# A change to a kernel

A Trainium2 kernel in raw Bass for eight cores. Each change is traced through the code before it is run; then its result is given, and at the end why.

## The inputs

From the reference program:

~~~python
kernel_name = 'mk_prb_d1_jaxref_4096_2d658f'
~~~

The reference program's inputs, by name, type and shape, before any split over the cores:

~~~text
L0_attn_x: float32 [1, 8192, 4096]
L0_attn_Wq: float32 [4096, 4096]
L0_attn_Wk: float32 [128, 4096]
L0_attn_Wv: float32 [128, 4096]
L0_attn_Wo: float32 [4096, 4096]
L0_ffn_gate_q: int32 [4096, 11008]
L0_ffn_gate_s: float32 [32, 11008]
L0_ffn_up_q: int32 [4096, 11008]
L0_ffn_up_s: float32 [32, 11008]
L0_ffn_down_q: int32 [11008, 4096]
L0_ffn_down_s: float32 [86, 4096]
~~~

## The kernel

This version passes the check below.

~~~python
import contextlib
import math
import numpy as np
import ml_dtypes
import concourse.bass as bass
import concourse.mybir as mybir
from concourse.bass_utils import run_bass_kernel_spmd
F32 = mybir.dt.float32
BF16 = mybir.dt.bfloat16
I32 = mybir.dt.int32
I16 = mybir.dt.int16
AF = mybir.ActivationFunctionType
ALU = mybir.AluOpType
NCORE = 8
S = 8192
D = 4096
NH = 32
DH = 128
NJ = 32
TOWN = 1024
THALO = 1536
NIC = 86
NHS = 8
NTC = 8
SCALE = 1.0 / math.sqrt(DH)
EPS = 1e-5
BF16NP = ml_dtypes.bfloat16
ENGS = ("sync", "gpsimd", "tensor", "vector", "scalar")
NYA = 32
NYB = 32
NYC = NIC - NYA - NYB
_kept = iter(range(NYA + NYB))
_streamed = iter(range(NYA + NYB, NIC))
ORD = [next(_streamed) if n % 4 == 3 or n == NIC - 1 else next(_kept)
       for n in range(NIC)]
FEAT = (32 * np.arange(128)[None, :] + np.arange(NJ)[:, None]).reshape(-1)
SEG = [0] * 42 + [1] * 42 + [2] * 2
def _hidden_rows():
    rows = np.zeros((NIC, 128), np.int64)
    group = np.zeros((3, 128), np.int64)
    group[:, 0:86] = np.arange(86)
    m = np.arange(42)
    group[0, 86:], group[1, 86:] = 2 * m, 2 * m + 1
    group[2, 86:] = np.where(m < 21, 84, 85)
    for n, ic in enumerate(ORD):
        rows[ic, 0:86] = 128 * np.arange(86) + n
        if n < 84:
            rows[ic, 86:] = 128 * group[SEG[n], 86:] + 86 + n % 42
        else:
            rows[ic, 86:] = 128 * group[2, 86:] + 86 + 2 * (m % 21) + n - 84
    return rows, group
QBLK = [(0, 1), (0, 2), (0, 3), (1, 4), (2, 4), (3, 4)]
SGROUPS = [
    [(0, 0, 256), (1, 0, 256), (2, 0, 512), (3, 0, 512)],
    [(4, 0, 768), (5, 0, 768)],
    [(6, 256, 768), (7, 256, 768)],
    [(8, 512, 512), (9, 512, 512), (10, 768, 256), (11, 768, 256)],
]
VW = 130
class Sem:
    def __init__(self, stack, nc, name):
        self.h = stack.enter_context(nc.semaphore(name))
        self.v = 0
class Prog:
    def __init__(self):
        self.items = {e: [] for e in ENGS}
        self.passed = {e: {} for e in ENGS}
    def op(self, eng, emit, waits=(), sem=None, n=1):
        need = []
        for s, v in waits:
            if v > self.passed[eng].get(s, 0):
                self.passed[eng][s] = v
                need.append((s.h, v))
        tok = None
        if sem is not None:
            sem.v += n
            tok = (sem, sem.v)
        self.items[eng].append((need, emit, sem, n))
        return tok
    def run(self, nc):
        def replay(obj, recs):
            for need, emit, sem, n in recs:
                for h, v in need:
                    obj.wait_ge(h, v)
                ins = emit(obj)
                if sem is not None:
                    ins.then_inc(sem.h, n)
        with nc.Block() as blk:
            for e in ENGS:
                recs = self.items[e]
                if recs:
                    (blk.sync if e == "sync" else
                     blk.gpsimd if e == "gpsimd" else
                     blk.tensor if e == "tensor" else
                     blk.vector if e == "vector" else
                     blk.scalar)(lambda obj, recs=recs: replay(obj, recs))
def build_nc():
    nc = bass.Bass("TRN2", target_bir_lowering=False)
    def din(name, shape, dt):
        return nc.dram_tensor(name, shape, dt, kind="ExternalInput").ap()
    t_xs = din("xs", [12, 128, D], F32)
    t_wk = din("wkt", [128, D], F32)
    t_wv = din("wvt", [128, D], F32)
    t_wq = din("wqt", [NH, 128, D], F32)
    t_wo = din("wot", [NHS, 128, NJ * 512], F32)
    t_gq = din("gqt", [NIC, 128, D], I32)
    t_uq = din("uqt", [NIC, 128, D], I32)
    t_dq = din("dqt", [NHS, 128, NIC * 512], I32)
    t_su = din("sut", [22, 128, 1024], F32)
    t_sdn = din("sdt", [NHS, 3, 128, 512], F32)
    t_c1 = din("c1", [128, 2 * TOWN + 32], BF16)
    t_c2 = din("c2", [128, 2 * 512 + 24], BF16)
    t_ident = din("ident", [128, 128], BF16)
    t_y = nc.dram_tensor("y", [NTC, 128, D], F32, kind="ExternalOutput").ap()
    t_xa = nc.dram_tensor("xa", [NTC, 128, D], F32, kind="Internal").ap()
    t_ysp = nc.dram_tensor("ysp", [NIC - NYA, 128, TOWN], BF16,
                           kind="Internal").ap()
    BASE = 16512
    A_WR = BASE
    A_XNT = A_WR + 32768
    A_R1 = A_XNT + 65536
    A_R2 = A_R1 + 65536
    def sb(name, shape, dt, off):
        return nc.alloc_sbuf_tensor_at(name, shape, dt, offset=off)
    wr = [sb(f"wr{i}", [128, 2048], BF16, A_WR + 4096 * i) for i in range(8)]
    xnt = sb("xnt", [128, NJ * TOWN], BF16, A_XNT)
    yb = sb("yb", [128, NYB * TOWN], BF16, A_XNT)
    NXS = 4
    xst = [sb(f"xst{i}", [128, D], F32, A_R1 + 16384 * i)
           for i in range(NXS)]
    xnb = [sb(f"xnb{i}", [128, D], BF16, A_R1 + 16384 * i)
           for i in range(NXS)]
    at = sb("at", [128, NH * TOWN], BF16, A_R1)
    ya = sb("ya", [128, NYA * TOWN], BF16, A_R1)
    o = A_R2
    c1 = sb("c1_sb", [128, 2 * TOWN + 32], BF16, o); o += 4160
    cosq, sinq = c1[:, 0:TOWN], c1[:, TOWN:2 * TOWN]
    blend = c1[:, 2 * TOWN:2 * TOWN + 32].bitcast(F32)
    ident = sb("ident_sb", [128, 128], BF16, o); o += 256
    krt = sb("krt", [128, THALO], BF16, o); o += 3072
    vaug = sb("vaug", [128, 12 * VW], BF16, o); o += 3136
    A_QR = o
    qr = [sb(f"qr{i}", [128, TOWN], BF16, o + 2048 * i) for i in range(3)]
    o += 6144
    rt1 = sb("rt1", [128, 512], F32, o); o += 2048
    rt2 = sb("rt2", [128, 512], F32, o); o += 2048
    rs = [sb(f"rs{i}", [128, 6], F32, o + 32 * i) for i in range(2)]; o += 64
    dd = [sb(f"dd{i}", [128, 4], F32, o + 32 * i) for i in range(2)]; o += 64
    rc = [sb(f"rc{i}", [128, 4], F32, o + 32 * i) for i in range(2)]; o += 64
    ww = [sb(f"ww{i}", [128, 4], F32, o + 32 * i) for i in range(2)]; o += 64
    w12 = [sb(f"w12{i}", [128, 2], F32, o + 32 * i) for i in range(2)]
    o += 64
    ct = [sb(f"ct{i}", [128, 128], F32, o + 512 * i) for i in range(2)]
    o += 1024
    ac = [sb(f"ac{i}", [128, 256], BF16, o + 512 * i) for i in range(2)]
    o += 1024
    A_PT = o
    pt = [sb(f"pt{i}", [128, 6144], BF16, o + 12288 * i) for i in range(2)]
    o += 24576
    assert o <= 229344
    p = A_PT
    xnth = [sb("xnth0", [128, NJ * 256], BF16, p),
            sb("xnth1", [128, NJ * 256], BF16, A_R1)]
    p += 16384
    vt = sb("vt", [128, 512], BF16, p); p += 1024
    c2 = sb("c2_sb", [128, 2 * 512 + 24], BF16, p); p += 2112
    cosh, sinh, vm = c2[:, 0:512], c2[:, 512:1024], c2[:, 1024:1048]
    epst = sb("epst", [128, 1], F32, p); p += 32
    bst = [sb(f"bst{i}", [128, 48], F32, p + 192 * i) for i in range(2)]
    p += 384
    mv = [sb(f"mv{i}", [128, 2], F32, p + 32 * i) for i in range(2)]; p += 64
    sd = [sb(f"sd{i}", [128, 1], F32, p + 32 * i) for i in range(2)]; p += 64
    rstd = [sb(f"rstd{i}", [128, 1], F32, p + 32 * i) for i in range(2)]
    p += 64
    nmr = [sb(f"nmr{i}", [128, 1], F32, p + 32 * i) for i in range(2)]
    p += 64
    assert p <= A_PT + 24576
    NXO = 8
    xo = [sb(f"xo{i}", [128, 512], F32,
             A_PT + 2048 * i if i < 6 else A_QR + 2048 * (i - 6))
          for i in range(NXO)]
    su = [sb(f"su{i}", [128, 1024], F32, A_R2 + 4096 * i) for i in range(2)]
    f = A_QR + 4096
    sdn = [sb(f"sdn{i}", [128, 512], F32, f + 2048 * i) for i in range(3)]
    f += 2048 * 3
    assert A_R2 + 8192 + 2048 <= A_QR and f + 2048 <= A_PT
    NYT = 3
    f2 = A_PT + 12288
    sg = [sb(f"sg{i}", [128, TOWN], F32, f2 + 4096 * i) for i in range(2)]
    f2 += 8192
    yt = [sb(f"yt{i}", [128, TOWN], BF16,
             f2 + 2048 * i if i < 2 else f) for i in range(NYT)]
    assert f2 + 4096 <= A_PT + 24576
    NYR = 7
    yc = [sb(f"yc{i}", [128, TOWN], BF16,
             A_R2 + 8192 if i == 0 else
             A_R2 + 2048 * (i - 1) if i < 5 else
             A_PT + 12288 + 2048 * (i - 5)) for i in range(NYR)]
    st = contextlib.ExitStack()
    with st:
        ps = st.enter_context(nc.psum_tensor("ps", [128, 4096], F32))
        def bank(i):
            return ps[:, i * 512:(i + 1) * 512]
        def bankbf(i):
            return bank(i).bitcast(BF16)
        def sem(name):
            return Sem(st, nc, name)
        s_pe, s_dve, s_act = sem("s_pe"), sem("s_dve"), sem("s_act")
        s_x = [sem(f"s_x{i}") for i in range(NXS)]
        s_c1 = sem("s_c1")
        s_c2 = sem("s_c2")
        s_id = sem("s_id")
        s_xp = [sem(f"s_xp{i}") for i in range(3)]
        s_w = [sem(f"s_w{i}") for i in range(8)]
        s_su = [sem(f"s_su{i}") for i in range(2)]
        s_sd = [sem(f"s_sd{i}") for i in range(3)]
        s_xo = [sem(f"s_xo{i}") for i in range(NXO)]
        s_yt = [sem(f"s_yt{i}") for i in range(NYT)]
        s_yb = [sem(f"s_yb{i}") for i in range(4)]
        s_yc = [sem(f"s_yc{i}") for i in range(NYR)]
        P = Prog()
        def pe(emit, waits=(), inc=True):
            return P.op("tensor", emit, waits, s_pe if inc else None)
        def dve(emit, waits=()):
            return P.op("vector", emit, waits, s_dve)
        def act(emit, waits=()):
            return P.op("scalar", emit, waits, s_act)
        def dma(eng, out, in_, waits, sm):
            return P.op(eng, lambda e: e.dma_start(out, in_), waits, sm, 16)
        bank_free = [[] for _ in range(8)]
        halves = []
        for src in (t_wk, t_wv):
            halves += [(src[:, c:c + 2048], 2048) for c in (0, 2048)]
        for h in range(NH):
            halves += [(t_wq[h][:, c:c + 2048], 2048)
                       for c in (0, 2048)]
        H_Q = 4
        H_O = len(halves)
        for hs in range(NHS):
            halves += [(t_wo[hs][:, c:c + 2048], 2048)
                       for c in range(0, NJ * 512, 2048)]
        H_G = len(halves)
        for ic in range(NIC):
            for src in (t_gq, t_uq):
                halves += [(src[ic][:, c:c + 2048], 2048)
                           for c in (0, 2048)]
        H_D = len(halves)
        for hs in range(NHS):
            for i0 in range(0, NIC, 4):
                n = 512 * min(4, NIC - i0)
                halves.append((t_dq[hs][:, i0 * 512:i0 * 512 + n], n))
        NHALF = len(halves)
        NPH = (NIC + 3) // 4
        w_landed = {}
        w_ready = {}
        su_landed = {}
        sd_landed = {}
        def w_load(i, waits=()):
            src, n = halves[i]
            sl = i % 8
            dst = wr[sl][:, 0:n]
            if i >= H_G:
                dst = dst.bitcast(I16)
            w_landed[i] = dma("gpsimd", dst, src, waits, s_w[sl])
            if i < H_G:
                w_ready[i] = w_landed[i]
        def w_release(i, tok):
            if i + 8 < NHALF:
                w_load(i + 8, [tok])
        NG = 22
        def su_load(g, waits):
            if g < NG:
                su_landed[g] = dma("sync", su[g % 2][:, :], t_su[g], waits,
                                   s_su[g % 2])
        def sd_load(hs, seg, waits):
            if hs < NHS:
                sd_landed[(hs, seg)] = dma("sync", sdn[seg][:, :],
                                           t_sdn[hs, seg], waits, s_sd[seg])
        def dq_op(w, scale, waits):
            n, c = w.shape[-1], scale.shape[-1]
            w3 = w.rearrange("p (a c) -> p a c", c=c)
            s3 = scale.unsqueeze(1).broadcast_to([128, n // c, c])
            return dve(lambda v: v.scalar_tensor_tensor(
                w3, w.bitcast(I16).rearrange("p (a c) -> p a c", c=c), -8.0,
                s3, ALU.add, ALU.mult), waits)
        def dequant(i):
            if i < H_G or i >= NHALF or i in w_ready:
                return
            n = halves[i][1]
            w = wr[i % 8]
            if i < H_D:
                ic, which = (i - H_G) // 4, (i - H_G) // 2 % 2
                g, c = ic // 4, which * 512 + ic % 4 * 128
                w_ready[i] = dq_op(w[:, 0:n], su[g % 2][:, c:c + 128],
                                   [w_landed[i], su_landed[g]])
                if (i - H_G) % 16 == 15:
                    su_load(g + 2, [w_ready[i]])
                return
            hs, q = (i - H_D) // NPH, (i - H_D) % NPH
            for seg in range(3):
                ps_ = [p for p in range(4 * q, 4 * q + n // 512)
                       if SEG[p] == seg]
                if not ps_:
                    continue
                a, b = ps_[0] - 4 * q, ps_[-1] + 1 - 4 * q
                w_ready[i] = dq_op(w[:, a * 512:b * 512], sdn[seg][:, :],
                                   [w_landed[i], sd_landed[(hs, seg)]])
                if ps_[-1] == NIC - 1 or SEG[ps_[-1] + 1] != seg:
                    sd_load(hs + 1, seg, [w_ready[i]])
        XORD = [2, 3, 4, 5, 6, 7, 8, 9, 0, 1, 10, 11]
        x_landed = {}
        x_norm = {}
        def x_load(n):
            if n == 0:
                x_piece[:] = [dma("sync", xst[0][:, c * 1024:(c + 1) * 1024],
                                  t_xs[XORD[0]][:, c * 1024:(c + 1) * 1024],
                                  [], s_x[0] if c == 3 else s_xp[c])
                              for c in range(4)]
                x_landed[0] = x_piece[3]
                return
            waits = [x_tr[n - NXS]] if n >= NXS else []
            x_landed[n] = dma("sync", xst[n % NXS][:, :], t_xs[XORD[n]],
                              waits, s_x[n % NXS])
        x_piece = []
        id_landed = dma("scalar", ident[:, :], t_ident, [], s_id)
        for n in range(NXS):
            x_load(n)
        epst_set = dve(lambda v: v.memset(epst[:, :], EPS))
        xt_i = 0
        xt_evac = {}
        def tr_bank():
            nonlocal xt_i
            xt_i += 1
            return 4 + xt_i % 4
        def x_stats(n, between=()):
            x, p2 = xst[n % NXS], n % 2
            between = dict(between)
            for c in range(8):
                t = dve(lambda v, c=c: v.bn_stats(
                    bst[p2][:, c * 6:(c + 1) * 6],
                    x[:, c * 512:(c + 1) * 512]),
                    [x_piece[c // 2] if n == 0 else x_landed[n]])
                if c in between:
                    between[c]()
            x_stat[n] = dve(lambda v: v.bn_aggr(mv[p2][:, :], bst[p2][:, :]),
                            [t])
        x_stat = {}
        x_half = {}
        x_scale = {}
        def x_root(n):
            p2 = n % 2
            x_sd[n] = act(lambda s: s.activation(
                sd[p2][:, :], mv[p2][:, 1:2], AF.Sqrt, bias=epst[:, :],
                scale=1.0), [x_stat[n], epst_set])
        x_sd = {}
        def x_rstd(n):
            p2 = n % 2
            t = dve(lambda v: v.reciprocal(rstd[p2][:, :], sd[p2][:, :]),
                    [x_sd[n]])
            x_scale[n] = dve(lambda v: v.scalar_tensor_tensor(
                nmr[p2][:, :], mv[p2][:, 0:1], -1.0, rstd[p2][:, :],
                ALU.mult, ALU.mult), [t])
        def x_normal(n):
            x, p2 = xst[n % NXS], n % 2
            w = D // 2 if n in (0, 11) else D
            for c in range(0, D, w):
                x_norm[n] = act(lambda s, c=c: s.activation(
                    xnb[n % NXS][:, c:c + w], x[:, c:c + w], AF.Identity,
                    bias=nmr[p2][:, :], scale=rstd[p2][:, :]),
                    [x_scale[n]] + ([x_norm[n]] if c else []))
                x_half[(n, c // 2048)] = x_norm[n]
        def x_turn(n):
            for jb in range(4):
                b = tr_bank()
                def tr(t, jb=jb, b=b):
                    for k in range(8):
                        j = jb * 8 + k
                        ins = t.transpose(
                            bankbf(b)[:, k * 128:(k + 1) * 128],
                            xnb[n % NXS][:, j * 128:(j + 1) * 128],
                            ident[:, :])
                    return ins
                t_tr = pe(tr, [x_half.get((n, jb // 2), x_norm[n]),
                               id_landed] + bank_free[b])
                turned[(n, jb)] = b, t_tr
            x_tr[n] = t_tr
            if n + NXS < 12:
                x_load(n + NXS)
        turned = {}
        def x_copy(n, eng, *jbs):
            ti = XORD[n]
            if 2 <= ti < 10:
                dst, w, off = xnt, TOWN, (ti - 2) * 128
            else:
                dst, w, off = xnth[ti // 10], 256, (ti % 2) * 128
            d3 = dst[:, :].rearrange("p (j t) -> p j t", t=w)
            for jb in jbs:
                b, t_tr = turned[(n, jb)]
                oap = d3[:, jb * 8:(jb + 1) * 8, off:off + 128]
                iap = bankbf(b).rearrange("p (j t) -> p j t", t=128)
                if eng is act:
                    ev = act(lambda s, oap=oap, iap=iap: s.activation(
                        oap, iap, AF.Copy, bias=0.0, scale=1.0), [t_tr])
                else:
                    ev = dve(lambda v, oap=oap, iap=iap: v.tensor_copy(
                        oap, iap), [t_tr])
                bank_free[b] = [ev]
                xt_evac.setdefault(n, []).append(ev)
        x_tr = {}
        rt_free = []
        def rope_steps(dst, src, cos, sin, waits, done):
            n = src.shape[-1]
            dve(lambda v: v.tensor_tensor(rt1[:, 0:n], src, cos, ALU.mult),
                waits + rt_free)
            dve(lambda v: v.tensor_tensor(rt2[64:128, 0:n], src[0:64, :],
                                          sin[0:64, :], ALU.mult))
            yield
            t_src = dve(lambda v: v.tensor_tensor(
                rt2[0:64, 0:n], src[64:128, :], sin[64:128, :], ALU.mult))
            t = dve(lambda v: v.tensor_tensor(dst, rt1[:, 0:n], rt2[:, 0:n],
                                              ALU.add), [t_src])
            rt_free[:] = [t]
            done(t_src, t)
        k_ready = {}
        v_ready = []
        def kv_half(rhs, n, which, half, waits=(), b=None, c0=0):
            b = 2 + which if b is None else b
            i = 2 * which + half
            def mm(t):
                for j in range(half * 16, half * 16 + 16):
                    ins = t.matmul(
                        bank(b)[:, c0:c0 + n],
                        wr[i][:, (j % 16) * 128:(j % 16 + 1) * 128],
                        rhs(j), start=(j == 0), stop=(j == NJ - 1))
                return ins
            return pe(mm, list(waits) + [w_ready[i]]
                      + (bank_free[b] if half == 0 else []), inc=half == 1)
        def k_finish(t_k, n, kcol, cos, sin, c_landed, b=2):
            def done(t_src, t):
                bank_free[b] = [t_src]
                for kc in range(kcol // 128, (kcol + n) // 128):
                    k_ready[kc] = t
            return rope_steps(krt[:, kcol:kcol + n], bank(b)[:, 0:n], cos,
                              sin, [t_k, c_landed], done)
        def v_copy(t_v, n, b=3):
            nonlocal vt_full
            vt_full = act(lambda s: s.activation(
                vt[:, 0:n], bank(b)[:, 0:n], AF.Copy, bias=0.0, scale=1.0),
                [t_v] + v_tr)
            bank_free[b] = [vt_full]
        vt_full = None
        v_tr = []
        def v_finish(n, kcol):
            b = tr_bank()
            def vtr(te):
                for k in range(n // 128):
                    ins = te.transpose(bankbf(b)[:, k * 128:(k + 1) * 128],
                                       vt[:, k * 128:(k + 1) * 128],
                                       ident[:, :])
                return ins
            t_tr = pe(vtr, [vt_full] + bank_free[b])
            v_tr[:] = [t_tr]
            k0 = kcol // 128
            ev = act(lambda s: s.activation(
                vaug[:, :].rearrange("p (k n) -> p k n", n=VW)[
                    :, k0:k0 + n // 128, 0:128],
                bankbf(b)[:, 0:n].rearrange("p (k n) -> p k n", n=128),
                AF.Copy, bias=0.0, scale=1.0), [t_tr])
            bank_free[b] = [ev]
            v_ready.append(ev)
        q_tok = {}
        rope_tok = {}
        def q_part(h, g):
            ts, half = g // 2, g % 2
            i = H_Q + 2 * h + half
            def mm(t):
                for k in range(16):
                    j = half * 16 + k
                    ins = t.matmul(
                        bank(ts)[:, :], wr[i % 8][:, k * 128:(k + 1) * 128],
                        xnt[:, j * TOWN + ts * 512:j * TOWN + ts * 512 + 512],
                        start=(j == 0), stop=(j == NJ - 1))
                return ins
            t = pe(mm, [w_ready[i]] + xnt_ready[ts]
                   + (bank_free[ts] if half == 0 else []))
            if ts == 1:
                w_release(i, t)
            if half == 1:
                q_tok[(h, ts)] = t
        def q_rope(h, ts, part):
            c = ts * 512 + part * 256
            waits = [q_tok[(h, ts)], c1_landed]
            if (h - 3, 3) in sc_tok:
                waits.append(sc_tok[(h - 3, 3)])
            def done(t_src, t):
                bank_free[ts] = [t_src]
                rope_tok[(h, 2 * ts + part)] = t
            yield from rope_steps(
                qr[h % 3][:, c:c + 256],
                bank(ts)[:, part * 256:part * 256 + 256],
                cosq[:, c:c + 256], sinq[:, c:c + 256], waits, done)
        sc_tok = {}
        xnt_ready = {0: [], 1: []}
        def evacuated(n):
            return xt_evac[n]
        def own(ts):
            return lambda j: xnt[:, j * TOWN + ts * 512:
                                 j * TOWN + ts * 512 + 512]
        def halo(side):
            return lambda j: xnth[side][:, j * 256:j * 256 + 256]
        def rest(*steps):
            for st_ in steps:
                for _ in st_:
                    pass
        def kv_pair(which, pair, waits=()):
            c = pair * 256
            rhs = lambda j: xnt[:, j * TOWN + c:j * TOWN + c + 256]
            kv_half(rhs, 256, which, 0, waits, c0=c)
            return kv_half(rhs, 256, which, 1, c0=c)
        def step(n, at2=None, at4=None, at6=None):
            def scale():
                x_rstd(n - 1)
                x_normal(n - 1)
            def bank0():
                x_copy(n - 2, dve, 0)
            between = {1: scale, 2: at2, 3: bank0 if n in (6, 7, 8) else None,
                       4: at4, 6: at6}
            x_stats(n, {c: f for c, f in between.items() if f is not None})
            x_root(n)
            x_turn(n - 1)
            x_copy(n - 1, act, *((1, 2, 3) if n < 8 else (0, 1, 2, 3)))
        def both(r):
            return lambda: next(r, None), lambda: next(r, None)
        w_load(0, [x_landed[2]])
        w_load(1, [x_landed[2]])
        w_load(2, [x_landed[3]])
        w_load(3, [x_landed[3]])
        x_stats(0)
        x_root(0)
        x_rstd(0)
        x_normal(0)
        c1_landed = dma("scalar", c1[:, :], t_c1, [], s_c1)
        c2_landed = dma("scalar", c2[:, :], t_c2, [], s_c2)
        for n in (1, 2, 3):
            x_stats(n)
            x_root(n)
            x_turn(n - 1)
            x_copy(n - 1, dve, 0)
            x_rstd(n)
            x_normal(n)
            x_copy(n - 1, act, 1, 2, 3)
        kv_pair(0, 0, evacuated(1))
        x_turn(3)
        x_stats(4, {3: lambda: x_copy(3, dve, 0)})
        x_copy(3, act, 1, 2, 3)
        x_root(4)
        kv_pair(1, 0)
        xnt_ready[0] = evacuated(3)
        t_k = kv_pair(0, 1, xnt_ready[0])
        step(5)
        w_load(4, [x_landed[5]])
        w_load(5, [x_landed[5]])
        t_v = kv_pair(1, 1)
        step(6)
        rope = k_finish(t_k, 512, 256, cosq[:, 0:512], sinq[:, 0:512],
                        c1_landed)
        step(7, None, *both(rope))
        rest(rope)
        q_part(0, 0)
        v_copy(t_v, 512)
        step(8)
        w_load(6, [x_landed[10]])
        w_load(7, [x_landed[10]])
        v_finish(512, 256)
        q_part(0, 1)
        rope = q_rope(0, 0, 0)
        step(9, None, *both(rope))
        rest(rope)
        xnt_ready[1] = evacuated(7)
        kv_half(own(1), 512, 0, 0, xnt_ready[1])
        t_k = kv_half(own(1), 512, 0, 1)
        rope = q_rope(0, 0, 1)
        step(10, None, *both(rope))
        rest(rope)
        kv_half(own(1), 512, 1, 0)
        t_v = kv_half(own(1), 512, 1, 1)
        rope = k_finish(t_k, 512, 768, cosq[:, 512:1024],
                        sinq[:, 512:1024], c1_landed)
        step(11, None, *both(rope))
        x_rstd(11)
        x_normal(11)
        rest(rope)
        v_copy(t_v, 512)
        kv_half(halo(0), 256, 0, 0, evacuated(9))
        t_k = kv_half(halo(0), 256, 0, 1)
        v_finish(512, 768)
        x_turn(11)
        x_copy(11, act, 1, 3)
        x_copy(11, dve, 0, 2)
        kv_half(halo(0), 256, 1, 0)
        t_v = kv_half(halo(0), 256, 1, 1)
        v_copy(t_v, 256)
        pt_free = {0: [t_v], 1: []}
        rest(k_finish(t_k, 256, 0, cosh[:, 0:256], sinh[:, 0:256],
                      c2_landed))
        q_part(0, 2)
        v_finish(256, 0)
        q_part(0, 3)
        rest(q_rope(0, 1, 0), q_rope(0, 1, 1))
        v_ready.append(dve(lambda v: v.tensor_copy(
            vaug[:, :].rearrange("p (k n) -> p k n", n=VW)[:, :, 128:130],
            vm.rearrange("p (k n) -> p k n", n=2)), [c2_landed]))
        PTOFF = []
        c0 = 0
        for grp in SGROUPS:
            for kc, q0, n in grp:
                PTOFF.append((c0, q0))
                c0 += n
        sg_tok = {}
        av_tok = {}
        comb = {}
        at_ready = {}
        def scores(h, g):
            def mm(t):
                col = 0
                for kc, q0, n in SGROUPS[g]:
                    d0 = 0
                    while d0 < n:
                        m = min(n - d0, 512 - (col + d0) % 512)
                        ins = t.matmul(
                            ps[:, 1024 + col + d0:1024 + col + d0 + m],
                            krt[:, kc * 128:(kc + 1) * 128],
                            qr[h % 3][:, q0 + d0:q0 + d0 + m],
                            start=True, stop=True)
                        d0 += m
                    col += n
                return ins
            last_q = max(q0 + n for _, q0, n in SGROUPS[g])
            t = pe(mm, [rope_tok[(h, p)] for p in range(last_q // 256)]
                   + [k_ready[kc] for kc, _, _ in SGROUPS[g]]
                   + bank_free[2] + bank_free[3] + bank_free[4])
            sc_tok[(h, g)] = t
            if g == 0 and h >= 2:
                pt_free[h % 2] = [av_tok[(h - 2, 3)]]
            t = act(lambda s: s.activation(
                pt[h % 2][:, g * 1536:(g + 1) * 1536], ps[:, 1024:2560],
                AF.Sigmoid, bias=0.0, scale=SCALE), [t] + pt_free[h % 2])
            sg_tok[(h, g)] = t
            for b in (2, 3, 4):
                bank_free[b] = [t]
        def av(h, b, between):
            def mm(t):
                for qi in range(2):
                    qc = 2 * b + qi
                    for part in range(3):
                        for k2 in range(2):
                            kc = 2 * (b + part) + k2
                            off, q0 = PTOFF[kc]
                            ins = t.matmul(
                                ps[:, (5 + qi) * 512 + part * VW:
                                   (5 + qi) * 512 + part * VW + VW],
                                pt[h % 2][:, off + qc * 128 - q0:
                                          off + qc * 128 - q0 + 128],
                                vaug[:, kc * VW:(kc + 1) * VW],
                                start=(k2 == 0), stop=(k2 == 1))
                return ins
            t = pe(mm, [sg_tok[(h, 3)]] + v_ready + bank_free[5]
                   + bank_free[6])
            av_tok[(h, b)] = t
            p2 = b % 2
            r = ps[:, 2560 + 128:]
            sums = bass.AP(r.tensor, r.offset,
                           [r.ap[0], [512, 2], [VW, 2], [VW, 2]])
            v3 = lambda x: x[:, :].rearrange("p (c t) -> p c t", t=2)
            t = dve(lambda v: v.tensor_reduce(
                v3(dd[p2]), sums, mybir.AxisListType.X, ALU.add), [t])
            t = dve(lambda v: v.reciprocal(rc[p2][:, :], dd[p2][:, :]), [t])
            t_w = dve(lambda v: v.tensor_tensor(
                ww[p2][:, :], rc[p2][:, :], blend[:, 4 * b:4 * b + 4],
                ALU.mult), [t])
            dve(lambda v: v.tensor_reduce(
                w12[p2][:, :], v3(ww[p2]), mybir.AxisListType.X, ALU.add),
                [t_w])
            ap = lambda qi, part: ps[:, (5 + qi) * 512 + part * VW:
                                     (5 + qi) * 512 + part * VW + 128]
            for qi in range(2):
                t_c = act(lambda s, qi=qi: s.activation(
                    ct[qi][:, :], ap(qi, 0), AF.Identity, bias=0.0,
                    scale=ww[p2][:, 2 * qi:2 * qi + 1]), [t_w])
            next(between, None)
            t1 = (s_dve, s_dve.v)
            for qi in range(2):
                dve(lambda v, qi=qi: v.scalar_tensor_tensor(
                    ct[qi][:, :], ap(qi, 1), w12[p2][:, qi:qi + 1],
                    ct[qi][:, :], ALU.mult, ALU.add), [t1, t_c])
            t2 = (s_dve, s_dve.v)
            tr = [tr_tok[(h, b - 2)]] if b >= 2 else (
                [tr_tok[(h - 1, b + 2)]] if h else [])
            for qi in range(2):
                t = dve(lambda v, qi=qi: v.scalar_tensor_tensor(
                    ac[p2][:, qi * 128:(qi + 1) * 128], ap(qi, 2),
                    ww[p2][:, 2 * qi + 1:2 * qi + 2], ct[qi][:, :],
                    ALU.mult, ALU.add), [t2] + tr)
            bank_free[5] = [t]
            bank_free[6] = [t]
            comb[(h, b)] = t
            for _ in between:
                pass
        tr_tok = {}
        def av_tr(h, b):
            def mm(t):
                for qi in range(2):
                    qc = 2 * b + qi
                    ins = t.transpose(bankbf(7)[:, qc * 128:(qc + 1) * 128],
                                      ac[b % 2][:, qi * 128:(qi + 1) * 128],
                                      ident[:, :])
                return ins
            tr_tok[(h, b)] = pe(mm, [comb[(h, b)]]
                                + (bank_free[7] if b == 0 else []))
            if b == 3:
                t = act(lambda s: s.activation(
                    at[:, h * TOWN:(h + 1) * TOWN], bankbf(7), AF.Copy,
                    bias=0.0, scale=1.0), [tr_tok[(h, b)]])
                bank_free[7] = [t]
                at_ready[h] = t
        NFK = 28
        def o_fill(tc, k0, k1):
            def mm(t):
                for k in range(k0, k1):
                    i = H_O + k // 4
                    ins = t.matmul(
                        bank(tc), at[:, k * TOWN + tc * 128:
                                     k * TOWN + tc * 128 + 128],
                        wr[i % 8][:, k % 4 * 512:k % 4 * 512 + 512],
                        start=(k == 0), stop=False)
                return ins
            pe(mm, [w_ready[H_O + k // 4] for k in range(k0, k1)]
               + [at_ready[k1 - 1]] + (bank_free[tc] if k0 == 0 else []),
               inc=False)
        def ropes(h, g):
            if g == 4:
                h, g = h + 1, 0
            if g < 2 and 0 < h < NH:
                return q_rope(h, 1, g)
            if g >= 2 and h + 1 < NH:
                return q_rope(h + 1, 0, g - 2)
            return iter(())
        fills = {}
        for tc in range(2):
            for n in range(2):
                fills[(NH - 1, 2 * tc + n)] = [
                    (tc, n * NFK // 2, (n + 1) * NFK // 2)]
        for g in range(4):
            fills[(NH, g)] = [(2 + g, 0, NFK * 3 // 4)] if g < 3 else [
                (2 + n, NFK * 3 // 4, NFK) for n in range(3)]
        xo_tok = {}
        xo_landed = {}
        def xo_load(src, hs, extra=(), eng="scalar"):
            for tc in range(NTC):
                xo_landed[tc] = dma(
                    eng, xo[tc][:, :],
                    src[tc][:, hs * 512:(hs + 1) * 512],
                    xo_tok[tc] + list(extra), s_xo[tc])
        scores(0, 0)
        q_part(1, 0)
        scores(0, 1)
        kv_half(halo(1), 256, 0, 0, evacuated(11), 5)
        t_k = kv_half(halo(1), 256, 0, 1, b=5)
        rest(k_finish(t_k, 256, 1280, cosh[:, 256:512], sinh[:, 256:512],
                      c2_landed, 5))
        scores(0, 2)
        kv_half(halo(1), 256, 1, 0, b=6)
        t_v = kv_half(halo(1), 256, 1, 1, b=6)
        v_copy(t_v, 256, 6)
        for i in range(4):
            w_release(i, t_k if i < 2 else t_v)
        q_part(1, 1)
        v_finish(256, 1280)
        scores(0, 3)
        rest(ropes(0, 2))
        q_part(1, 2)
        rest(ropes(0, 3))
        q_part(1, 3)
        rest(ropes(0, 4))
        pt_free[1] = [t_k, t_v, v_ready[-1], k_ready[11], v_ready[0]]
        for h in range(1, NH + 1):
            if h == NH:
                xo_tok.update({tc: [av_tok[(NH - 2, 3)], sc_tok[(NH - 1, 3)]]
                               for tc in range(NTC)})
                xo_load(t_xs[2:10], 0, eng="sync")
            for g in range(4):
                if h < NH:
                    scores(h, g)
                if h + 1 < NH:
                    q_part(h + 1, g)
                for fill in fills.get((h, g), []):
                    o_fill(*fill)
                av(h - 1, g, ropes(h, g + 1))
                if g >= 1:
                    av_tr(h - 1, g - 1)
                elif h >= 2:
                    av_tr(h - 2, 3)
        attn_done = [av_tok[(NH - 1, 3)], comb[(NH - 1, 3)],
                     sg_tok[(NH - 1, 3)]]
        def xo_evac(dst, hs):
            for tc in range(NTC):
                t = dve(lambda v, tc=tc: v.tensor_tensor(
                    xo[tc][:, :], bank(tc), xo[tc][:, :], ALU.add),
                    [xo_landed[tc], pass_tok[(hs, tc)]])
                bank_free[tc] = [t]
                xo_tok[tc] = [dma("scalar",
                                  dst[tc][:, hs * 512:(hs + 1) * 512],
                                  xo[tc][:, :], [t], s_xo[tc])]
        pass_tok = {}
        for tc in range(5):
            o_fill(tc, NFK, NH - 1)
        av_tr(NH - 1, 3)
        def pass_half(hs, i, ks, nk, lhs, lwaits, tcs=range(NTC)):
            for tc in tcs:
                first, last = ks[0] == 0, ks[-1] == nk - 1
                def mm(t, tc=tc):
                    for k in ks:
                        ins = t.matmul(
                            bank(tc), lhs(k, tc),
                            wr[i % 8][:, k % 4 * 512:k % 4 * 512 + 512],
                            start=(k == 0), stop=(k == nk - 1))
                    return ins
                t = pe(mm, [w_ready[i]] + lwaits
                       + (bank_free[tc] if first else []),
                       inc=last or tc == NTC - 1)
                if last:
                    pass_tok[(hs, tc)] = t
            if tcs[-1] == NTC - 1:
                w_release(i, t)
            return t
        r2_free = attn_done + [at_ready[NH - 1]]
        def at_lhs(k, tc):
            return at[:, k * TOWN + tc * 128:k * TOWN + tc * 128 + 128]
        for hs in range(NHS):
            for q in range(8):
                i = H_O + hs * 8 + q
                for d2 in range(4, 6):
                    dequant(i + d2)
                ks = list(range(4 * q, 4 * q + 4))
                lw = [at_ready[ks[-1]]] if hs == 0 else []
                if hs == 0 and q == 7:
                    pass_half(hs, i, [NH - 1], NJ, at_lhs, lw, range(5))
                t_o = pass_half(hs, i, ks, NJ, at_lhs, lw,
                                range(5, NTC) if hs == 0 else range(NTC))
            xo_evac(t_xa, hs)
            if hs + 1 < NHS:
                xo_load(t_xs[2:10], hs + 1)
            if hs == 0:
                for g in range(2):
                    su_load(g, r2_free + [t_o])
                for seg in range(3):
                    sd_load(0, seg, r2_free + [t_o])
        o_read = t_o
        xa_stored = [x for tk in xo_tok.values() for x in tk]
        y_tok = {}
        ysp_stored = {}
        yt_free = {i: [] for i in range(NYT)}
        pend = None
        yc_landed = {}
        yc_n = 0
        def yc_load():
            nonlocal yc_n
            n = yc_n
            if n >= NHS * NYC:
                return
            yc_n += 1
            sl, ic = n % NYR, NYA + NYB + n % NYC
            yc_landed[n] = dma("sync", yc[sl][:, :], t_ysp[ic - NYA],
                               yc_free[sl] + [ysp_stored[ic]], s_yc[sl])
        for ic in range(NIC):
            par = ic % 2
            for which in range(2):
                i0 = H_G + ic * 4 + which * 2
                dequant(i0 + 4)
                dequant(i0 + 5)
                if which == 0 and pend is not None:
                    pic, sl, toks = pend
                    ysp_stored[pic] = dma("sync", t_ysp[pic - NYA],
                                          yt[sl][:, :], toks, s_yt[sl])
                    yt_free[sl] = [ysp_stored[pic]]
                    pend = None
                if which == 0 and ic == NIC - 1:
                    su_read = w_ready[H_D - 1]
                    yc_free = {n: r2_free if n == 0 else
                               [su_read] if n < 5 else
                               [y_tok[(NIC - 2, 1)]] for n in range(NYR)}
                    while yc_n < NYR:
                        yc_load()
                outs = []
                for ts in range(2):
                    b = 4 * par + 2 * which + ts
                    for half in range(2):
                        i = i0 + half
                        def mm(t, i=i, b=b, half=half, ts=ts):
                            for k in range(16):
                                j = half * 16 + k
                                ins = t.matmul(
                                    bank(b),
                                    wr[i % 8][:, k * 128:(k + 1) * 128],
                                    xnt[:, j * TOWN + ts * 512:
                                        j * TOWN + ts * 512 + 512],
                                    start=(j == 0), stop=(j == NJ - 1))
                            return ins
                        t = pe(mm, [w_ready[i]]
                               + (bank_free[b] if half == 0 else []),
                               inc=(ts == 1 or half == 1))
                        if ts == 1:
                            w_release(i, t)
                    outs.append(t)
                if which == 0:
                    si = []
                    for ts in range(2):
                        waits = [outs[ts]]
                        if ic >= 2:
                            waits.append(y_tok[(ic - 2, ts)])
                        elif ic == 0:
                            waits += attn_done + [at_ready[NH - 1]]
                        t = act(lambda s, ts=ts, par=par: s.activation(
                            sg[par][:, ts * 512:(ts + 1) * 512],
                            bank(4 * par + ts), AF.Silu, bias=0.0,
                            scale=1.0), waits)
                        bank_free[4 * par + ts] = [t]
                        si.append(t)
                else:
                    if ic < NYA:
                        dst, c, free = ya, ic * TOWN, [o_read]
                    else:
                        sl = ic % NYT
                        dst, c, free = yt[sl], 0, yt_free[sl]
                    for ts in range(2):
                        b = 4 * par + 2 + ts
                        t = dve(lambda v, ts=ts, par=par, b=b, dst=dst, c=c:
                                v.tensor_tensor(
                                    dst[:, c + ts * 512:c + ts * 512 + 512],
                                    sg[par][:, ts * 512:(ts + 1) * 512],
                                    bank(b), ALU.mult),
                                [si[ts], outs[ts]] + free)
                        bank_free[b] = [t]
                        y_tok[(ic, ts)] = t
                    if ic >= NYA:
                        pend = (ic, sl, [y_tok[(ic, 0)], y_tok[(ic, 1)]])
        gu_read = t
        gu_pe = (s_pe, s_pe.v)
        pic, sl, toks = pend
        ysp_stored[pic] = dma("sync", t_ysp[pic - NYA], yt[sl][:, :], toks,
                              s_yt[sl])
        xo_load(t_xa, 0, xa_stored)
        yb_landed = []
        for q in range(4):
            ic = NYA + 8 * q
            waits = [gu_pe] + [ysp_stored[x] for x in range(ic, ic + 8)]
            yb_landed.append(dma(
                "scalar", yb[:, q * 8 * TOWN:(q + 1) * 8 * TOWN].rearrange(
                    "p (a t) -> p a t", t=TOWN),
                t_ysp[8 * q:8 * q + 8].rearrange("a p t -> p a t"),
                waits, s_yb[q]))
        for hs in range(NHS):
            def lhs(k, tc, hs=hs):
                ic = ORD[k]
                if ic < NYA:
                    src, c = ya, ic * TOWN
                elif ic < NYA + NYB:
                    src, c = yb, (ic - NYA) * TOWN
                else:
                    n = hs * NYC + ic - NYA - NYB
                    src, c = yc[n % NYR], 0
                return src[:, c + tc * 128:c + tc * 128 + 128]
            n_half = NPH if hs + 1 < NHS else NPH - 3
            for q in range(n_half):
                i = H_D + hs * NPH + q
                dequant(i + 4)
                ks = list(range(4 * q, min(4 * q + 4, NIC)))
                lw = []
                used = []
                for k in ks:
                    ic = ORD[k]
                    if ic >= NYA + NYB:
                        used.append(hs * NYC + ic - NYA - NYB)
                        lw.append(yc_landed[used[-1]])
                    elif ic >= NYA and hs == 0:
                        lw.append(yb_landed[(ic - NYA) // 8])
                if hs == 0 and q == 0:
                    lw.append(y_tok[(NYA - 1, 1)])
                t = pass_half(hs, i, ks, NIC, lhs, lw)
                for n in used:
                    yc_free[n % NYR] = [t]
                    yc_load()
            for tc in range(NTC) if n_half < NPH else ():
                def mm(t, tc=tc):
                    for k in range(4 * n_half, NIC):
                        i = H_D + hs * NPH + k // 4
                        ins = t.matmul(
                            bank(tc), lhs(k, tc),
                            wr[i % 8][:, k % 4 * 512:k % 4 * 512 + 512],
                            start=False, stop=(k == NIC - 1))
                    return ins
                pass_tok[(hs, tc)] = pe(
                    mm, [w_ready[H_D + hs * NPH + q]
                         for q in range(n_half, NPH)]
                    + [yc_landed[hs * NYC + ORD[k] - NYA - NYB]
                       for k in range(4 * n_half, NIC)
                       if ORD[k] >= NYA + NYB])
            xo_evac(t_y, hs)
            if hs + 1 < NHS:
                xo_load(t_xa, hs + 1)
        P.op("sync", lambda sy: sy.nop(), [x for tk in xo_tok.values() for x in tk])
        P.run(nc)
    return nc
def _rope_tables():
    inv = (1.0 / (10000.0 ** (np.arange(0, DH, 2, dtype=np.float32) / DH))
           ).astype(np.float32)
    tpos = np.arange(S, dtype=np.float32)
    f = np.outer(tpos, inv)
    cosf = np.zeros((S, DH), np.float32)
    sinf = np.zeros((S, DH), np.float32)
    cosf[:, 0::2] = np.cos(f)
    cosf[:, 1::2] = np.cos(f)
    sinf[:, 0::2] = np.sin(f)
    sinf[:, 1::2] = np.sin(f)
    return cosf, sinf
def _blend_for_core(c):
    bl = np.zeros((128, 16), np.float32)
    for b in range(4):
        for qi in range(2):
            alpha = (qi * 128 + np.arange(128, dtype=np.float32)) / 255.0
            if c == 0 and b == 0:
                alpha = np.ones(128, np.float32)
            bl[:, b * 4 + qi * 2] = 1.0 - alpha
            bl[:, b * 4 + qi * 2 + 1] = alpha
    return bl
def kernel(L0_attn_x, L0_attn_Wq, L0_attn_Wk, L0_attn_Wv, L0_attn_Wo,
           L0_ffn_gate_q, L0_ffn_gate_s, L0_ffn_up_q, L0_ffn_up_s,
           L0_ffn_down_q, L0_ffn_down_s):
    x = np.ascontiguousarray(np.asarray(L0_attn_x).reshape(S, D),
                             dtype=np.float32)
    Wq = np.asarray(L0_attn_Wq, np.float32)
    Wk = np.asarray(L0_attn_Wk, np.float32)
    Wv = np.asarray(L0_attn_Wv, np.float32)
    Wo = np.asarray(L0_attn_Wo, np.float32)
    gate_q = np.asarray(L0_ffn_gate_q, np.int32)
    up_q = np.asarray(L0_ffn_up_q, np.int32)
    down_q = np.asarray(L0_ffn_down_q, np.int32)
    gate_s = np.asarray(L0_ffn_gate_s, np.float32)
    up_s = np.asarray(L0_ffn_up_s, np.float32)
    down_s = np.asarray(L0_ffn_down_s, np.float32)
    x, Wq, Wk, Wv = x[:, FEAT], Wq[:, FEAT], Wk[:, FEAT], Wv[:, FEAT]
    Wo = Wo[FEAT]
    rows, group = _hidden_rows()
    hid = rows.reshape(-1)
    gate_q, up_q = gate_q[FEAT][:, hid], up_q[FEAT][:, hid]
    down_q = down_q[hid][:, FEAT]
    sut = np.zeros((22, 128, 2, 4, 128), np.float32)
    for which, s in enumerate((gate_s, up_s)):
        s = np.repeat(s[:, hid], 4, axis=0).reshape(128, NIC, 128)
        for ic in range(NIC):
            sut[ic // 4, :, which, ic % 4] = s[:, ic]
    sut = sut.reshape(22, 128, 1024)
    sdt = np.ascontiguousarray(
        down_s[:, FEAT][group].reshape(3, 128, NHS, 512).transpose(2, 0, 1, 3))
    wqt = np.ascontiguousarray(
        Wq.reshape(NH, DH, NJ, 128).transpose(0, 3, 2, 1).reshape(NH, 128, D))
    wkt = np.ascontiguousarray(
        Wk.reshape(DH, NJ, 128).transpose(2, 1, 0).reshape(128, D))
    wvt = np.ascontiguousarray(
        Wv.reshape(DH, NJ, 128).transpose(2, 1, 0).reshape(128, D))
    wot = np.ascontiguousarray(
        Wo.reshape(NHS, 512, NJ, 128).transpose(0, 3, 2, 1)
        .reshape(NHS, 128, NJ * 512))
    gqt = np.ascontiguousarray(
        gate_q.reshape(NJ, 128, NIC, 128).transpose(2, 1, 0, 3)
        .reshape(NIC, 128, D))
    uqt = np.ascontiguousarray(
        up_q.reshape(NJ, 128, NIC, 128).transpose(2, 1, 0, 3)
        .reshape(NIC, 128, D))
    dqt = np.ascontiguousarray(
        down_q.reshape(NIC, 128, NHS, 512)[ORD].transpose(2, 1, 0, 3)
        .reshape(NHS, 128, NIC * 512))
    ident = np.eye(128).astype(BF16NP)
    cosf, sinf = _rope_tables()
    in_maps = []
    for c in range(NCORE):
        lo = 1024 * c - 256
        xs = np.zeros((THALO, D), np.float32)
        a, b = max(0, lo), min(S, lo + THALO)
        xs[a - lo:b - lo] = x[a:b]
        cpad = np.zeros((THALO, DH), np.float32)
        spad = np.zeros((THALO, DH), np.float32)
        vpad = np.zeros(THALO, np.float32)
        cpad[a - lo:b - lo] = cosf[a:b]
        spad[a - lo:b - lo] = sinf[a:b]
        vpad[a - lo:b - lo] = 1.0
        rows = np.r_[256:1280, 0:256, 1280:1536]
        cosb = np.ascontiguousarray(cpad[rows].T).astype(BF16NP)
        sinT = spad[rows].T
        sinb = np.concatenate([sinT[64:], -sinT[:64]], 0).astype(BF16NP)
        vmask = np.repeat(vpad.reshape(12, 128).T[:, :, None], 2, 2)
        in_maps.append(dict(
            xs=xs.reshape(12, 128, D), wqt=wqt, wkt=wkt, wvt=wvt, wot=wot,
            gqt=gqt, uqt=uqt, dqt=dqt, sut=sut, sdt=sdt,
            c1=np.concatenate(
                [cosb[:, :TOWN], sinb[:, :TOWN],
                 _blend_for_core(c).view(BF16NP)], 1),
            c2=np.concatenate(
                [cosb[:, TOWN:], sinb[:, TOWN:],
                 vmask.reshape(128, 24).astype(BF16NP)], 1),
            ident=ident))
    nc = build_nc()
    res = run_bass_kernel_spmd(nc, in_maps, core_ids=list(range(NCORE)))
    y = np.empty((S, D), np.float32)
    y[:, FEAT] = np.concatenate(
        [np.asarray(r["y"], np.float32).reshape(TOWN, D)
         for r in res.results], axis=0)
    return y.reshape(1, S, D)
~~~

## The check

Each version is built for the chip and then run in the instruction-level simulator with its race detector on. The run must end, and the outputs must be finite and agree with the reference within bounds. A version can fail by a data race, a semaphore race, a deadlock, NaN or inf, wrong values, a read of memory that it has not written, or a refusal by the build. The simulator fills memory that was never written with NaN and refuses most reads of bytes that still belong to an earlier tile. The race detector takes semaphore waits and drains, with what follows from them, as order. Queue order serves between TensorE's matmuls and transposes, except in the row-tile case below; on another engine it does not order a compute instruction's write after an earlier compute instruction's read, whatever the distance. It also counts as data races, when nothing orders them, two engines on one PSUM bank and 32-partition quadrant, reads included; two matmuls from different row tiles of one tiling mode into one bank and quadrant; and two Pool instructions in which different Q7 cores both read or both write the same 16 partitions, the cores being counted from each operand's start partition. A wait on an engine's compute instruction covers its earlier compute instructions. Most reads of SBUF or PSUM bytes last written under another tensor's name are refused, padding included.

## Change 1, to the kernel above

~~~diff
--- before.py
+++ after.py
@@ -523,12 +523,12 @@
                 x_normal(n - 1)
             def bank0():
                 x_copy(n - 2, dve, 0)
-            between = {1: scale, 2: at2, 3: bank0 if n in (6, 7, 8) else None,
+            between = {1: scale, 2: at2, 3: bank0 if n > 5 else None,
                        4: at4, 6: at6}
             x_stats(n, {c: f for c, f in between.items() if f is not None})
             x_root(n)
             x_turn(n - 1)
-            x_copy(n - 1, act, *((1, 2, 3) if n < 8 else (0, 1, 2, 3)))
+            x_copy(n - 1, act, 1, 2, 3)
         def both(r):
             return lambda: next(r, None), lambda: next(r, None)
         w_load(0, [x_landed[2]])
@@ -568,11 +568,11 @@
         rest(rope)
         q_part(0, 0)
         v_copy(t_v, 512)
+        q_part(0, 1)
         step(8)
         w_load(6, [x_landed[10]])
         w_load(7, [x_landed[10]])
         v_finish(512, 256)
-        q_part(0, 1)
         rope = q_rope(0, 0, 0)
         step(9, None, *both(rope))
         rest(rope)
@@ -590,6 +590,7 @@
         x_rstd(11)
         x_normal(11)
         rest(rope)
+        x_copy(10, dve, 0)
         v_copy(t_v, 512)
         kv_half(halo(0), 256, 0, 0, evacuated(9))
         t_k = kv_half(halo(0), 256, 0, 1)
~~~

### Trace

1. The diff, hunk by hunk.
 - `between` key 3: `bank0` now runs for n = 6..11 (was 6, 7, 8). It calls `x_copy(n - 2, dve, 0)`, touching a transpose bank among 4..7, `bank_free`, `xt_evac` and `xnt`/`xnth`.
 - `x_copy(n - 1, act, 1, 2, 3)` now holds for every step; it was all four pieces for n >= 8.
 - `q_part(0, 1)` moves ahead of `step(8)` (PSUM bank 0, weight slot 5).
 - `x_copy(10, dve, 0)` is added after `rest(rope)`, before `v_copy(t_v, 512)`.

2. Is every piece still copied exactly once? Step 8 leaves tile 7 piece 0 to step 9; step 9 leaves tile 8 to step 10; step 10 leaves tile 9 to step 11; step 11 leaves tile 10 to the added line. Tile 11 keeps its own copies, act 1, 3 and dve 0, 2. At the early end, step 5 leaves tile 4 to step 6, as before. The coverage is complete.

3. Do the consumers wait for the moved copies? `xnt_ready[1] = evacuated(7)` follows `step(9)`, so the list holds three act tokens and the dve token. `evacuated(9)` is taken after `step(11)`, which has appended tile 9 piece 0. Tile 8 piece 0 is an earlier DVE compute instruction, and a wait on an engine's compute instruction covers its earlier compute ones. `evacuated(11)` contains later DVE tokens than the added tile 10 copy. These reads of `xnt` and `xnth` are ordered.

4. `q_part(0, 1)`: g = 1 gives ts = 0, half = 1, i = 5. `w_load(5, ...)` was issued after `step(5)`, so `w_ready[5]` exists. It continues bank 0 after `q_part(0, 0)` with start false at j = 16. No release follows because ts is 0. `q_tok[(0, 0)]` is set earlier than before and `q_rope(0, 0, 0)` still comes later. This move closes.

5. Transpose banks: `tr_bank` increments `xt_i` and returns `4 + xt_i % 4`. Tile 0 takes xt_i 1..4, banks 5, 6, 7, 4. No `v_finish` precedes `step(8)`, so tile 7, turned in `step(8)`, takes xt_i 29..32, again banks 5, 6, 7, 4. Piece 0 of tile 7 sits in bank 5.
 Among successive tiles, does `x_turn(n - 1)` reuse bank 5 before its delayed copy? In each step after step 5 `x_stats(n, ...)` records the copy of tile n-2 piece 0 before `x_turn(n - 1)` reads `bank_free` (tile 3's is recorded before `step(5)`), so tile against tile closes.

6. The other caller of `tr_bank` is `v_finish`. After `step(8)` comes `v_finish(512, 256)`: xt_i = 33, 33 % 4 = 1, bank 5. That is the bank holding tile 7 piece 0, and its copy is now emitted only inside `step(9)`. What does the V transpose wait on? `pe(vtr, [vt_full] + bank_free[b])`. `bank_free[5]` is still the token of the tile 6 piece 0 copy, made by `bank0` in `step(8)`; the copy of tile 7 has not been recorded.

7. Could another path order them? `vt_full` comes from `v_copy(t_v, 512)`, ACT work issued before `step(8)`. The PE can run vtr straight after tile 7's transposes. On the other side, the DVE copy of piece 0 waits only on `t_tr` of tile 7; its earlier DVE neighbours wait on `x_landed[9]` and, through `x_rstd(8)`, on `x_root(8)`, which precedes the `v_finish` evacuation on ACT. Neither chain contains the V transpose or the copy in the needed direction. So four PE transposes write bank 5, columns 0..511 in bf16, all quadrants, while DVE has an unordered read of columns 0..1023 there. The Trainium skill's PSUM page states that a TensorE write and a VectorE read on one bank and quadrant need a semaphore between them.

8. Further in the same place: `v_finish` evacuates bank 5 on ACT after its own `t_tr`, and the DVE copy has no order with that read either, a second bank conflict. If the V transpose lands first, tile 7's features 0..3 would hold V data.

9. The second V transpose, `v_finish(512, 768)`: tiles 8, 9, 10 take xt_i 34..45, banks 6, 7, 4, 5, so xt_i = 46 gives bank 6, tile 10 piece 0. Here the added `x_copy(10, dve, 0)` has already set `bank_free[6]`, so the transpose waits. This one closes.

10. Weighing: coverage, consumer waits and the moved `q_part` hold. Bank 5 after `step(8)` has a PE write and a DVE read with nothing ordering them on any schedule. Wrong values may follow, but the unordered access is the certain fault and is expected to be reported first, as a data race.

Verdict before the run: it fails with a data race (chance of passing: 3 in 100).

### Result

The version failed with a data race.

~~~text
PsumBankConflict: PSUM bank conflict (core 0): PE WRITE(ps) and the earlier DVE READ(ps) both use PSUM bank 5, partitions 0-31, and nothing orders them: the earlier instruction is DVE instruction #116 and engine PE is only synchronized with DVE instructions through #104.
Prior Instruction I-27413 : DVE TensorCopy out=[dt.bfloat16@xnt_51_set+896:[[32768, 128], [1024, 8], [1, 128]]] in=[dt.bfloat16@ps_set+5120:[[8192, 128], [1, 1024]]]  update:S[s_dve]++1
Current Instruction I-2546 :  PE Matmult out=[dt.bfloat16@ps_set+5120:[[8192, 128], [1, 128]]] in=[dt.bfloat16@ident_sb_64_set:[[128, 128], [1, 128]], dt.bfloat16@vt_90_set:[[512, 128], [1, 128]]] start_tensor_calc=True stop_tensor_calc=True is_transpose=True tile_size=(128, 128) tile_position=(0, 0) 
~~~

## Trying a fix

Steps 6 and 7 found this fault: PE I-2546 is the `v_finish(512, 256)` transpose from `vt` into bank 5, and DVE #116 is tile 7's piece 0 copy; PE is synchronized only through #104. The repair tried here records that copy, still on DVE, before `v_finish`.

~~~diff
--- before.py
+++ after.py
@@ -524,5 +524,5 @@
             def bank0():
                 x_copy(n - 2, dve, 0)
-            between = {1: scale, 2: at2, 3: bank0 if n > 5 else None,
+            between = {1: scale, 2: at2, 3: bank0 if n > 5 and n != 9 else None,
                        4: at4, 6: at6}
             x_stats(n, {c: f for c, f in between.items() if f is not None})
@@ -573,4 +573,5 @@
         w_load(6, [x_landed[10]])
         w_load(7, [x_landed[10]])
+        x_copy(7, dve, 0)
         v_finish(512, 256)
         rope = q_rope(0, 0, 0)
~~~

`bank_free[5]` becomes the token of tile 7's copy before `v_finish` reads it, so the V transpose waits, and its ACT evacuation follows. Excluding n = 9 keeps one copy per piece, and `evacuated(7)` still holds four tokens. The copy waits on transposes whose DVE and ACT inputs come earlier, so no deadlock arises. Later V transposes take banks 6, 7 and 4, all with recorded copies. The remaining risk is an unseen order that the first fault hid. Chance of passing: 93 in 100.

The patched version passed the check.

The run confirms the patched order in the check; the patched version was not run on a chip. The patch cures the fault, because the V transpose now waits for tile 7's copy. Delayed piece 0 copies stay on DVE, as the change wanted. Given up is the placing of one of them: tile 7's now stands ahead of the `bn_stats` calls of `step(9)` instead of among them. The code shows no other place to mend.

## Why change 1 failed

The rule is the check's and that of the Trainium skill's PSUM page: a TensorE write and a VectorE read on one bank and quadrant must be ordered. Here the order has to come from a semaphore wait, and `bank_free[b]` supplies that wait only for a read recorded before the next user of the bank draws it. Before the change `x_copy(7, act, 0, 1, 2, 3)` was recorded ahead of `v_finish`, so `bank_free[5]` named the right read. A chip would be exposed to a collision error, wrong data or overwritten tile columns; not run.

The trace in hindsight. The forecast was right. Step 6 decided it, and step 7 ruled out another ordering path. The result confirms the pair, the bank and the tile.

In step 8, "features 0..3" is wrong as written: bf16 columns 0..511 hold the feature blocks j = 0..3, 128 features each.

The second fault of step 8, the V evacuation on ACT against the DVE copy in bank 5, is not named by the message; the code supports it. The patched version lacks it too: that evacuation waits for the V transpose, which waits for the copy.

To carry over. When a change delays the recording of a PSUM evacuation, list every use of the same bank, from the bank rotation or direct, between the write and the new place of the read, and check that `bank_free` at that point names that read or a later compute instruction of the same engine, or that another wait orders the two.
